# A change to a kernel

A Trainium2 kernel in raw Bass. Each change is traced through the code before it is run; then its result is given, and at the end why.

## The inputs

The reference program's inputs, by name, type and shape:

~~~text
x: float32 [16, 128, 128]
ctx_1024: float32 [16, 128, 128]
g_xattn: float32 [4]
g_ffn: float32 [4]
L0_xattn_W_proj: float32 [128, 128]
L0_xattn_b_proj: float32 [128]
L0_ffn_Wg: float32 [128, 8]
L0_ffn_W1: float32 [8, 128, 256]
L0_ffn_W2: float32 [8, 128, 256]
L0_ffn_W3: float32 [8, 256, 128]
L1_xattn_gamma_x: float32 [128]
L1_xattn_beta_x: float32 [128]
L1_xattn_gamma_l: float32 [128]
L1_xattn_beta_l: float32 [128]
L1_xattn_Wq: float32 [128, 512]
L1_xattn_Wkv: float32 [128, 1024]
L1_xattn_Wo: float32 [512, 128]
L1_ffn_router_w: float32 [16, 128]
L1_ffn_router_bias: float32 [16]
L1_ffn_up_proj: float32 [16, 128, 64]
L1_ffn_gate_proj: float32 [16, 128, 64]
L1_ffn_down_proj: float32 [16, 64, 128]
L1_ffn_sh_gate: float32 [128, 128]
L1_ffn_sh_up: float32 [128, 128]
L1_ffn_sh_down: float32 [128, 128]
L2_xattn_W_q: float32 [128, 128]
L2_xattn_b_q: float32 [128]
L2_xattn_W_k: float32 [128, 128]
L2_xattn_b_k: float32 [128]
L2_xattn_W_v: float32 [128, 128]
L2_xattn_b_v: float32 [128]
L2_xattn_W_out: float32 [128, 128]
L2_xattn_b_out: float32 [128]
L2_ffn_W_r: float32 [128, 128]
L2_ffn_W_k: float32 [128, 128]
L2_ffn_W_v: float32 [128, 128]
L2_ffn_mu_r: float32 [128]
L2_ffn_mu_k: float32 [128]
L3_xattn_Wq: float32 [128, 128]
L3_xattn_bq: float32 [128]
L3_xattn_Wk: float32 [128, 128]
L3_xattn_bk: float32 [128]
L3_xattn_Wv: float32 [128, 128]
L3_xattn_bv: float32 [128]
L3_xattn_Wo: float32 [128, 128]
L3_xattn_bo: float32 [128]
L3_ffn_Wr: float32 [8, 128]
L3_ffn_W1: float32 [8, 512, 128]
L3_ffn_b1: float32 [8, 512]
L3_ffn_W2: float32 [8, 128, 512]
L3_ffn_b2: float32 [8, 128]
~~~

## The kernel

This version passes the check below. Parts that the changes do not touch are left out, as marked.

~~~python
import concourse.bass as bass
from concourse import mybir
from contextlib import ExitStack
import numpy as np
FP32 = mybir.dt.float32
BF16 = mybir.dt.bfloat16
FP32R = mybir.dt.float32r
U32 = mybir.dt.uint32
I32 = mybir.dt.int32
ALU = mybir.AluOpType
ACT = mybir.ActivationFunctionType
AX = mybir.AxisListType
B, T, D = 16, 128, 128
EPS = 1e-5
NH, DH = 16, 8
HG = 4
NG = NH // HG
# ... lines 18 to 20 left out
WINDOW = 64
MASKED = -1e30
# ... lines 23 to 26 left out
SHARE = B * T
REGIONS = (E0 + 1, E1 + 1)
LINE = D + 4
# ... lines 30 to 35 left out
CONSTS = [("ident", 128), ("cos", T), ("sin", T), ("headmask", HG), ("earlier", T), ("mirror", T),
# ... lines 37 to 52 left out
def split(ap, b):
    return ap.rearrange("p (a b) -> p a b", b=b)
def over(ap, n, axis):
    p, a = ap.shape
    return ap.unsqueeze(axis).broadcast_to([p, n, a] if axis == 1 else [p, a, n])
# ... lines 58 to 61 left out
def wait(eng, sem, value):
    if not isinstance(value, int) or value > 0:
        eng.wait_ge(sem, value)
def wait_apart(eng, k, sem, value):
    wait(eng, sem, value)
    if not isinstance(value, int):
        eng.sem_inc(k.passed, 1)
def walk(eng, stages):
    lags = [lag for _, lag in stages]
    for t in range(min(lags), max(lags) + B):
        for stage, lag in stages:
            if 0 <= t - lag < B:
                stage(t - lag, (t - lag) % 2)
# ... lines 75 to 105 left out
def set_up(nc, ctx, k, a):
    def sb(name, shape, dt=FP32):
        return ctx.enter_context(nc.sbuf_tensor(name, shape, dt))
# ... lines 109 to 118 left out
    k.maskb = sb("mask_bias", [128, 128 + 4 * T], BF16)
# ... lines 120 to 146 left out
    k.half = sb("half_and_eps", [128, 2])
    k.logits = sb("logits", [128, B, E1])
# ... lines 149 to 153 left out
    k.small = sb("small", [128, 256])
    k.bank = ctx.enter_context(nc.psum_tensor("banks", [128, 8, 512], FP32))
def scratch(nc, ctx, k):
    k.e, k.pT, k.work, k.mid = (ctx.enter_context(nc.sbuf_tensor(name, shape, FP32)) for name, shape in (
        ("exps", [128, 2, 2048]), ("probs_keymajor", [128, 2048]), ("work", [128, 8192]), ("mid", [128, 1280])))
def expert_tiles(k, hidden, n_experts, biased):
    t = Core()
    t.blocks = SHARE * 2 // T + n_experts - 1
    e, w, p = k.e[:, :, :].rearrange("p s n -> p (s n)"), k.work, k.pT
# ... lines 163 to 175 left out
def layer_norm_steps(nc, k, sem, st, mv, rstd):
# ... lines 177 to 181 left out
    def deviation(pool, s, n):
        wait(pool, sem.stats, n)
        nc.gpsimd.tensor_tensor(rstd[:, s, 0:1], mv[:, s, 1:2], k.half[:, 1:2], ALU.add).then_inc(sem.var_eps, 1)
        wait(pool, sem.var_eps, n)
        nc.gpsimd.tensor_tensor(rstd[:, s, 1:2], rstd[:, s, 0:1], k.half[:, 0:1], ALU.pow).then_inc(sem.rstd, 1)
    def normalise(dve, dst, src, s, n):
        wait(dve, sem.rstd, n)
        return nc.vector.tensor_scalar(dst, src, mv[:, s, 0:1], rstd[:, s, 1:2], ALU.subtract, ALU.mult)
    return statistics, deviation, normalise
def routing_steps(nc, k, s, ld, n, layer):
    def choose(dve, b):
        wait(dve, s.logits_out, b + 1)
        nc.vector.max(k.top8[:, b, :], k.logits[:, b, 0:n]).then_inc(s.top, 1)
        wait(dve, s.top, b + 1)
        nc.vector.max_index(k.topi[:, b, :], k.top8[:, b, :], k.logits[:, b, 0:n]).then_inc(s.top_index, 1)
# ... lines 197 to 199 left out
        nc.vector.tensor_tensor(k.pick[:, b % 2, :, 0:n], over(k.topi[:, b, 0:2], n, 2), over(k.count[:, 0:n], 2, 1),
                                ALU.is_equal).then_inc(s.pick, 1)
    def place(dve, b, ranks):
        wait(dve, s.ranked, b + 1)
        wait(dve, s.slots, b)
        nc.vector.tensor_tensor(k.prod[:, :, 0:n], k.pick[:, b % 2, :, 0:n], over(ranks, 2, 1),
                                ALU.mult).then_inc(s.picked, 1)
# ... lines 207 to 209 left out
    def rank(pe, b, ranks):
# ... lines 211 to 214 left out
        nc.tensor.matmul(ranks, k.ones[:, 0, :], k.hist[:, 0, 0:n], start=True, stop=False)
        nc.tensor.matmul(ranks, k.ones[:, 0, :], k.hist[:, 1, 0:n], start=False, stop=False)
        nc.tensor.matmul(ranks, k.ones[:, 1, :], k.pick[:, b % 2, 0, 0:n], start=False, stop=False)
        nc.tensor.matmul(ranks, k.ones[:, 1, :], k.pick[:, b % 2, 1, 0:n], start=False, stop=True).then_inc(s.ranked, 1)
# ... lines 219 to 233 left out
    def send(pool, b):
        wait(pool, s.slots, b + 1)
        wait(pool, s.xh2, b + 1)
# ... lines 237 to 245 left out
def line_free(dve, s, ld, layer, b):
    wait(dve, s.xT2, b + 1 - LINES)
# ... lines 248 to 250 left out
def late_steps(nc, k, s, ld, layer):
# ... lines 252 to 259 left out
    def add_late(dve, b):
        wait(dve, ld.late[b % 2], 32 * (B // 2 * layer + b // 2 + 1))
        for j in range(2):
            wait(dve, s.half, b + 1) if j else None
            nc.vector.scalar_tensor_tensor(k.x[:, b, :], k.late[:, b % 2, j, 0:D], k.shares[:, j, b:b + 1], k.x[:, b, :],
                                           ALU.mult, ALU.add).then_inc(s.late if j else s.half, 1)
# ... lines 266 to 274 left out
def load_block(nc, sems, k, a, ld):
# ... lines 276 to 279 left out
    with nc.Block() as block:
# ... lines 281 to 301 left out
        def _(pe):
            pe.wait_ge(ld.consts, 16)
            pe.wait_ge(ld.rows, 32)
            for b in range(B):
                if b % 4 == 0:
                    pe.wait_ge(ld.ctx[b // 4], 16)
                last = nc.tensor.transpose(k.bank[:, b // 4, (b % 4) * T:(b % 4 + 1) * T], k.ctx[:, b, :], c["ident"])
                if b % 4 == 3:
                    last.then_inc(s.transposed, 1)
# ... lines 311 to 327 left out
        def _(dve):
# ... lines 329 to 332 left out
            nc.vector.memset(k.half[:, 0:1], -0.5).then_inc(s.zeroed, 1)
            nc.vector.memset(k.half[:, 1:2], EPS).then_inc(s.zeroed, 1)
            dve.wait_ge(s.tanh, 1)
            dve.wait_ge(ld.consts, 16)
            nc.vector.tensor_copy(k.maskb[:, 0:128], c["ident"]).then_inc(s.ready, 1)
            nc.vector.tensor_copy(k.ones[:, 1, :], c["earlier"]).then_inc(s.ready, 1)
            nc.vector.tensor_copy(split(k.maskb[:, 128:], T), over(c["window"], HG, 1)).then_inc(s.ready, 1)
            dve.wait_ge(ld.rows, 32)
            for n, (name, gate) in enumerate((("b_proj", 0), ("b_out", 2), ("b3o", 3))):
                nc.vector.tensor_scalar(k.tgb[:, n, :], rows[name], k.tg[:, gate:gate + 1], None,
                                        ALU.mult).then_inc(s.ready, 1)
# ... lines 344 to 353 stand in the diff
    MA, MB, PT = 6, 7, 4
    w = k.work
    qT = split(w[:, 0:256], T)
    kx = w[:, 1024:2048].rearrange("p (s j t) -> p s j t", s=2, j=HG)
    vpad = w[:, 2048:3072].rearrange("p (s h c) -> p s h c", s=2, h=NH)
    xh = split(w[:, 3072:3328], D)
    xhT = split(w[:, 3328:3584], T)
    kT = split(w[:, 3584:3840], T)
    ctxs = split(w[:, 3840:4096], T)
    ots = w[:, 4096:4608]
    o = w[:, 4608:4736]
    oT = w[:, 4736:4864]
    xh2 = split(w[:, 4864:5120], D)
# ... lines 367 to 373 stand in the diff
    if w_gate is not None:
        routing_names(sems, tag, s)
        choose, place, rank, begin, count, mark, send = routing_steps(nc, k, s, ld, n_gate, 0)
        then = following(s)
    if project:
        s.half, s.late = sems.new(tag, "half late")
        fetch, add_late = late_steps(nc, k, s, ld, 1)
    stats1, dev1, norm1 = layer_norm_steps(nc, k, s1, *first)
    stats2, dev2, norm2 = layer_norm_steps(nc, k, s2, *second)
    with nc.Block() as block:
        @block.sync
        def _(sp):
            sems.clear_last(sp)
            if not project:
                half = SHARE // 128 * LINE // 2
                for part, region in enumerate([k.regions[0]] * REGIONS[0] + [k.regions[1]] * REGIONS[1]):
                    if part == E0 + 1:
# ... lines 391 to 394 left out
                    from_ = (part if part <= E0 else part - REGIONS[0]) * SHARE
                    lines = region[from_:from_ + SHARE, :].rearrange("(p q) d -> p (q d)", p=128)
                    for i in range(2):
                        sp.dma_start(lines[:, i * half:i * half + half],
                                     k.mid[:, 0:half]).then_inc(ld.empty[part > E0], 16)
                sp.dma_start(a.weight_tiles[3][:, :], a.weights[3][:, 2 * E1 * H1:]).then_inc(ld.weights[3], 16)
                for i, from_ in enumerate((E1 * H1, 0)):
                    sp.dma_start(k.experts1[:, :, i * H1:i * H1 + H1],
                                 split(a.weights[3][:, from_:from_ + E1 * H1], H1)).then_inc(ld.weights[3], 16)
                for half in range(2):
                    sp.dma_start(k.experts1[0:H1, :, 2 * H1:].rearrange("h (e two) d -> h e two d", two=2)[:, :, half, :],
                                 a.down[half].rearrange("e h d -> h e d")).then_inc(ld.weights[3], 16)
                for n in (4, 5):
                    sp.dma_start(a.weight_tiles[n][:, :], a.weights[n]).then_inc(ld.weights[n], 16)
# ... lines 409 to 429 stand in the diff
                if w_gate is not None:
                    wait(pe, s.logits_out, b - 1)
                    wait(pe, s.xs2, b - 1)
                for g in range(NG):
                    last = nc.tensor.transpose(bank[:, MB, g * 128:(g + 1) * 128], ots[:, g * 128:(g + 1) * 128],
                                               c["ident"])
# ... lines 436 to 442 stand in the diff
                            wait(pe, s.ots, b)
                        for j in range(HG):
                            h = g * HG + j
                            last = nc.tensor.transpose(bank[:, PT + g % 2, j * T:(j + 1) * T],
                                                       k.e[:, sl, h * T:(h + 1) * T], c["ident"])
                        last.then_inc(s.ptr, 1)
                return stage
            def out_T(b, sl):
                wait(pe, s.o, b + 1)
                nc.tensor.transpose(bank[:, MB, 0:T], o, c["ident"]).then_inc(s.oTp, 1)
            def next_T(b, sl):
                wait(pe, s.xh2, b + 1)
                wait(pe, s.added, min(b + 2, B) if isinstance(b, int) else b + 2)
                if w_gate is not None:
                    wait(pe, s.logits_out, b)
                wait(pe, s.xs2, b)
                nc.tensor.transpose(bank[:, MB, 256:256 + T], k.line[:, b % LINES, 0, 0:D], c["ident"]).then_inc(s.xT2, 1)
            def ranks(b, sl):
                wait(pe, s.q, min(b + 7, B))
                rank(pe, b, bank[:, MA, 256:256 + n_gate])
            def in_T(b, sl):
                wait(pe, s.xh, b + 1)
                wait(pe, s.q, b)
                if project:
                    wait(pe, s.kT, b)
# ... lines 468 to 470 left out
                nc.tensor.transpose(bank[:, MA, 0:T], xh[:, sl, :], c["ident"]).then_inc(s.xTp, 1)
            def pv(b, sl):
                wait(pe, s.pT, b * NG + NG)
                wait(pe, s.vpad, b + 1)
                for g in range(NG):
                    for j in range(HG):
                        h = g * HG + j
                        last = nc.tensor.matmul(bank[32 * j:32 * j + 32, PT, g * T:(g + 1) * T], vpad[:, sl, h, :],
                                                k.pT[:, h * T:(h + 1) * T], start=True, stop=True)
                last.then_inc(s.pv, 1)
            def out(b, sl):
                wait(pe, s.oT, b + 1)
                nc.tensor.matmul(bank[:, MB, 128:256], oT, w_out, start=True, stop=True).then_inc(s.out, 1)
            def logits(b, sl):
                wait(pe, s.xs2, b + 1)
                nc.tensor.matmul(bank[:, MB, 384:384 + n_gate], xs2[:, sl, :], w_gate,
                                 start=True, stop=True).then_inc(s.logits, 1)
            def qkv(b, sl):
                wait(pe, s.xhT, b + 1)
                wait(pe, s.ctxs, b + 1)
                nc.tensor.matmul(bank[:, MA, 128:256], k.w["wq2"], xhT[:, sl, :], start=True, stop=True)
# ... lines 492 to 502 stand in the diff
        def _(dve):
            nc.vector.memset(vpad, 0.0).then_inc(s.padded, 1)
            dve.wait_ge(s.padded, 1)
# ... lines 506 to 523 stand in the diff
                heads = split(bank[:, MB, :], 32)
                nc.vector.reciprocal(rc, heads[:, :, DH:DH + 1].rearrange("p h o -> p (h o)")).then_inc(s.recip, 1)
                wait(dve, s.recip, b + 1)
                wait(dve, s.oTp, b)
                nc.vector.tensor_tensor(split(o, DH), heads[:, :, 0:DH], over(rc, DH, 2), ALU.mult).then_inc(s.o, 1)
            def add(b, sl):
                wait(dve, s.out, b + 1)
                wait(dve, s.biased, b + 1)
                nc.vector.scalar_tensor_tensor(at(k.x, b), bank[:, MB, 128:256], tg, at(k.x, b), ALU.mult,
                                               ALU.add).then_inc(s.added, 1)
            def stats_in(b, sl):
# ... lines 535 to 538 left out
                stats1(dve, at(k.x, b), sl, b + 1, s.xh)
            def norm_in(b, sl):
                wait(dve, s.xTp, b - 1)
                norm1(dve, xh[:, sl, :], at(k.x, b), sl, b + 1).then_inc(s.xh, 1)
            def stats_out(b, sl):
                wait(dve, s.added, b + 1)
                stats2(dve, at(k.x, b), sl, b + 1, s.xh2)
            def norm_out(b, sl):
                line_free(dve, s, ld, 0, b)
                norm2(dve, k.line[:, b % LINES, :, 0:D], over(k.x[:, b, :], 2, 1), sl, b + 1).then_inc(s.xh2, 1)
            def chosen(b, sl):
                choose(dve, b)
            def placed(b, sl):
                place(dve, b, bank[:, MA, 256:256 + n_gate])
            def values(b, sl):
# ... lines 554 to 564 stand in the diff
        def _(pool):
            pool.wait_ge(s.padded, 2)
            def dev_in(b, sl):
                dev1(pool, sl, b + 1)
                if project:
                    wait_apart(pool, k, s.qkv, b - 1)
                    nc.gpsimd.tensor_copy(ctxs[:, sl, :], at(k.ctxT, b)).then_inc(s.ctxs, 1)
            def bias(b, sl):
                wait_apart(pool, k, s.xh, b + 1)
                nc.gpsimd.tensor_tensor(at(k.x, b), at(k.x, b), tgb, ALU.add).then_inc(s.biased, 1)
            def dev_out(b, sl):
                dev2(pool, sl, b + 1)
# ... lines 577 to 583 stand in the diff
            def spread_values(b, sl):
                if project:
                    wait(pool, s.v, b + 1)
                wait_apart(pool, k, s.pv, b - 1)
                nc.gpsimd.tensor_copy(vpad[:, sl, :, 0:DH], split(at(vtok, b), DH)).then_inc(s.vpad, 1)
            def counted(b, sl):
                if b < B - 1:
                    count(pool, b)
            def sent(b, sl):
                if b == 0:
                    pool.wait_ge(ld.empty[0], 32 * (E0 + 1))
                send(pool, b)
            def fetched(b, sl):
                fetch(pool, b)
            if not project:
                begin(pool)
            walk(pool, [(fetched, -1), (dev_in, 0), (spread_values, 3), (spread_keys, 1), (bias, 4)]
                 if project else
                 [(dev_out, 7), (counted, 8), (spread_values, 5), (bias, 4), (spread_keys, 1), (sent, 8),
                  (dev_in, 0)])
            if not project:
# ... lines 605 to 613 stand in the diff
                    if g == 0:
                        wait(act, s.pv, b)
                    nc.scalar.activation(k.pT[:, g * 512:(g + 1) * 512], bank[:, PT + g % 2, :], ACT.Copy).then_inc(s.pT, 1)
            def out_T(b, sl):
                wait(act, s.oTp, b + 1)
                wait(act, s.out, b)
                nc.scalar.activation(oT, bank[:, MB, 0:T], ACT.Copy).then_inc(s.oT, 1)
            def next_T(b, sl):
                wait(act, s.xT2, b + 1)
                wait(act, s.logits, b - 1)
                nc.scalar.activation(xs2[:, sl, :], bank[:, MB, 256:256 + T], ACT.Copy).then_inc(s.xs2, 1)
            def in_T(b, sl):
                wait(act, s.xTp, b + 1)
                wait(act, s.qkv, b - 1)
                nc.scalar.activation(xhT[:, sl, :], bank[:, MA, 0:T], ACT.Copy).then_inc(s.xhT, 1)
            def queries(b, sl):
                if project:
                    wait(act, s.qkv, b + 1)
                    wait(act, s.keys, b - 1)
                    nc.scalar.activation(kT[:, sl, :], bank[:, MA, 256:384], ACT.Identity,
# ... lines 634 to 640 stand in the diff
                    nc.scalar.activation(qT[:, sl, :], bank[:, MA, 0:T], ACT.Copy).then_inc(s.q, 1)
            def outputs(b, sl):
                wait(act, s.pv, b + 1)
                wait(act, s.otr, b)
                nc.scalar.activation(ots, bank[:, PT, :], ACT.Copy).then_inc(s.ots, 1)
            def logits(b, sl):
# ... lines 647 to 655 stand in the diff
    s = Semaphores()
    (s.ch, s.lh, s.v, s.inT, s.q, s.k_ctx, s.k_lat, s.exp, s.scores, s.k1, s.kvT, s.k2, s.t1, s.k3, s.t2,
     s.q1, s.v1, s.norm, s.pT, s.oT, s.ptr, s.pv, s.added, s.logits_out, s.out, s.xh2, s.xs2, s.xT2,
     s.logits, s.inv, s.max, s.nmax, s.xh, s.kept) = sems.new("a1", """
        ch lh v inT q k_ctx k_lat exp scores k1 kvT k2 t1 k3 t2 q1 v1 norm pT oT ptr pv added logits_out
        out xh2 xs2 xT2 logits inv max nmax xh kept""")
    c, cols, bank, w = k.c, k.cols, k.bank, k.work
    MA, MB, PT = 6, 7, 4
    qT = w[:, 0:1024].rearrange("p (s h t) -> p s h t", s=2, h=L1P)
    kT = w[:, 2048:4096].rearrange("p (s h t) -> p s h t", s=2, h=L1P)
    v = w[:, 4096:6144].rearrange("p (s i n) -> p s i n", s=2, i=2)
# ... lines 667 to 670 left out
    ch, xh, lh, xh2, xs2 = (split(m[:, n * 256:(n + 1) * 256], 128) for n in range(5))
    mx = split(k.small[:, 0:16], L1H)
    nmx = split(k.small[:, 16:32], L1H)
    sums = split(k.small[:, 32:48], L1H)
    inv = split(k.small[:, 48:64], L1H)
# ... lines 676 to 679 left out
    s.half, s.late = sems.new("a1", "half late")
    fetch, add_late = late_steps(nc, k, s, ld, 0)
    stats_c, dev_c, norm_c = layer_norm_steps(nc, k, sc, *norm_scratch(k.small, 64))
    stats_x, dev_x, norm_x = layer_norm_steps(nc, k, sx, *norm_scratch(k.small, 96))
    stats_l, dev_l, norm_l = layer_norm_steps(nc, k, sl2, *norm_scratch(k.small, 128))
    stats_o, dev_o, norm_o = layer_norm_steps(nc, k, so, *norm_scratch(k.small, 160))
    tg = k.tg[:, 1:2]
    SCALE = L1D ** -0.5
    with nc.Block() as block:
# ... lines 689 to 693 left out
        def _(pe):
            def in_T(b, sl):
# ... lines 696 to 700 left out
            def scores(half):
                def stage(b, sl):
                    wait(pe, s.q, b + 1)
                    wait(pe, s.k_ctx, b + 1)
                    wait(pe, s.k_lat, b + 1)
                    wait(pe, s.exp, L1H * b - (L1H // 2 if half == 0 else 0))
                    for p in range(2 * half, 2 * half + 2):
                        for par in range(2):
                            rows_ = slice(64 * par, 64 * par + 64)
                            last = nc.tensor.matmul(bank[:, 2 * half + par, (p % 2) * 256:(p % 2) * 256 + 256],
                                                    qT[rows_, sl, p, :], kT[rows_, sl, p, :], start=True, stop=True)
                    last.then_inc(s.scores, 1)
                return stage
            def project(weight, part, done, gate):
                def stage(b, sl):
                    gate(b)
                    for p in range(L1P):
                        last = nc.tensor.matmul(bank[:, MA, p * T:(p + 1) * T], k.w[weight][:, p * 128:(p + 1) * 128],
                                                kvT[:, sl, part * T:(part + 1) * T], start=True, stop=True)
                    last.then_inc(done, 1)
                return stage
# ... lines 722 to 725 left out
            def values(i):
                def stage(b, sl):
                    wait(pe, s.q, b + 1) if i == 0 else wait(pe, s.v, 2 * b + 1)
                    nc.tensor.matmul(bank[:, MA, :], kvT[:, sl, i * T:(i + 1) * T], k.w["wv1"], start=True,
                                     stop=True).then_inc(s.v1, 1)
                return stage
            def probs(g0):
                def stage(b, sl):
                    for g in range(g0, g0 + 2):
                        wait(pe, s.norm, b * L1H + 2 * g + 2)
                        wait(pe, s.pT, b * 4 + (g - 1))
                        if g == 0:
                            wait(pe, s.oT, b)
                        for j in range(4):
                            n = g * 4 + j
                            last = nc.tensor.transpose(bank[:, PT + g % 2, j * T:(j + 1) * T],
                                                       k.e[:, sl, n * T:(n + 1) * T], c["ident"])
                        last.then_inc(s.ptr, 1)
                return stage
            def pv(b, sl):
                wait(pe, s.pT, b * 4 + 4)
                wait(pe, s.v, 2 * b + 2)
                for p in range(L1P):
                    for i in range(2):
                        for par in range(2):
                            h = 2 * p + par
                            n = 4 * (p // 2) + 2 * par + p % 2
                            last = nc.tensor.matmul(bank[64 * par:64 * par + 64, PT, p * T:(p + 1) * T],
                                                    v[:, sl, i, h * L1D:(h + 1) * L1D],
                                                    k.pT[:, (2 * n + i) * T:(2 * n + i + 1) * T], start=i == 0, stop=i == 1)
                last.then_inc(s.pv, 1)
            def out(b, sl):
                wait(pe, s.oT, b + 1)
                wait(pe, s.added, b)
                wait(pe, s.logits_out, b - 1)
                wait(pe, s.picked, b - 2)
                for p in range(L1P):
                    last = nc.tensor.matmul(bank[:, MB, 0:D], oT[:, p * 128:(p + 1) * 128],
                                            k.w["wo1"][:, p * D:(p + 1) * D], start=p == 0, stop=p == L1P - 1)
                last.then_inc(s.out, 1)
            def next_T(b, sl):
                wait(pe, s.xh2, b + 1)
                wait(pe, s.added, min(b + 2, B) if isinstance(b, int) else b + 2)
                wait(pe, s.logits_out, b)
                wait(pe, s.xs2, b)
                wait(pe, s.picked, b - 1)
                nc.tensor.transpose(bank[:, MB, 128:256], k.line[:, b % LINES, 0, 0:D], c["ident"]).then_inc(s.xT2, 1)
            def logits(b, sl):
                wait(pe, s.xs2, b + 1)
                wait(pe, s.logits_out, b)
                nc.tensor.matmul(bank[:, MB, 256:256 + E1], xs2[:, sl, :], k.w["wg1"], start=True,
                                 stop=True).then_inc(s.logits, 1)
            def ranks(b, sl):
                wait(pe, s.logits_out, min(b + 2, B))
# ... lines 780 to 784 left out
            walk(pe, [(out, 4), (k_ctx, 1), (probs(0), 3), (k_rot, 1), (probs(2), 3), (next_T, 5), (k_lat, 1),
                      (logits, 5), (query, 1), (pv, 3), (values(0), 1), (ranks, 6), (scores(0), 1), (values(1), 1),
                      (scores(1), 1), (in_T, 0), (shared, 7)])
            then.tensor(pe)
        @block.vector
        def _(dve):
            def normalise(b, sl):
                wait(dve, s.exp, L1H * b + L1H)
                nc.vector.reciprocal(inv[:, sl, :], sums[:, sl, :]).then_inc(s.inv, 1)
                wait(dve, s.inv, b + 1)
                for h in range(L1H):
                    part = k.e[:, sl, h * 256:(h + 1) * 256]
                    nc.vector.tensor_scalar(part, part, inv[:, sl, h:h + 1], None, ALU.mult).then_inc(s.norm, 1)
            def rope_cos(b, sl):
                wait(dve, s.k1, b + 1)
                wait(dve, s.k_ctx, b)
                nc.vector.tensor_tensor(split(t1, T), split(bank[:, MA, :], T), over(c["cos"], L1P, 1),
                                        ALU.mult).then_inc(s.t1, 1)
            def rope_sin(b, sl):
                wait(dve, s.k2, b + 1)
                nc.vector.tensor_tensor(split(t2, T), split(bank[:, MA, :], T), over(c["sin"], L1P, 1),
                                        ALU.mult).then_inc(s.t2, 1)
            def maximum(b, sl):
                wait(dve, s.scores, 2 * b + 2)
                wait(dve, s.exp, L1H * (b - 1))
                nc.vector.tensor_reduce(mx[:, sl, :], bank[:, 0:4, :].rearrange("p g (j t) -> p (g j) t", j=2), AX.X,
                                        ALU.max).then_inc(s.max, 1)
                wait(dve, s.max, b + 1)
                nc.vector.tensor_scalar(nmx[:, sl, :], mx[:, sl, :], -SCALE, None, ALU.mult).then_inc(s.nmax, 1)
            def values(b, sl):
                wait(dve, s.v1, 2 * b + 1)
                wait(dve, s.pv, b - 1)
                nc.vector.tensor_copy(v[:, sl, 0, :], bank[:, MA, :]).then_inc(s.v, 1)
            def add(b, sl):
                wait(dve, s.out, b + 1)
                wait(dve, s.xh, b + 1)
                nc.vector.scalar_tensor_tensor(at(k.x, b), bank[:, MB, 0:D], tg, at(k.x, b), ALU.mult,
                                               ALU.add).then_inc(s.added, 1)
            def stats_in(b, sl):
                add_late(dve, b)
                stats_x(dve, at(k.x, b), sl, b + 1, s.xh)
                stats_c(dve, at(k.ctx, b), sl, b + 1, s.ch)
            def norm_in(b, sl):
                wait(dve, s.lh, b - 1)
                norm_x(dve, xh[:, sl, :], at(k.x, b), sl, b + 1).then_inc(s.xh, 1)
                wait(dve, s.inT, b - 1)
                norm_c(dve, ch[:, sl, :], at(k.ctx, b), sl, b + 1).then_inc(s.ch, 1)
                wait(dve, s.xh, b + 1)
                stats_l(dve, xh[:, sl, :], sl, b + 1, s.lh)
            def norm_latent(b, sl):
                wait(dve, s.inT, b - 1)
                norm_l(dve, lh[:, sl, :], xh[:, sl, :], sl, b + 1).then_inc(s.lh, 1)
            def stats_out(b, sl):
                wait(dve, s.added, b + 1)
                stats_o(dve, at(k.x, b), sl, b + 1, s.xh2)
            def norm_out(b, sl):
                line_free(dve, s, ld, 1, b)
                norm_o(dve, k.line[:, b % LINES, :, 0:D], over(k.x[:, b, :], 2, 1), sl, b + 1).then_inc(s.xh2, 1)
            def chosen(b, sl):
                choose(dve, b)
            def placed(b, sl):
                place(dve, b, bank[:, MB, 320:320 + E1])
            def logits(b, sl):
                wait(dve, s.logits, b + 1)
                nc.vector.tensor_tensor(at(k.logits, b)[:, 0:E1], bank[:, MB, 256:256 + E1], k.rows["router_bias"],
                                        ALU.add).then_inc(s.logits_out, 1)
# ... lines 851 to 853 left out
            walk(dve, [(rope_cos, 2), (norm_out, 6), (chosen, 7), (rope_sin, 2), (maximum, 3), (logits, 6),
                       (norm_in, 1), (stats_in, 0), (values, 2), (stats_out, 5), (placed, 7), (norm_latent, 1),
# ... lines 856 to 858 left out
        def _(pool):
# ... lines 860 to 866 left out
            def rope_add(b, sl):
                wait(pool, s.t1, b + 1)
                wait(pool, s.t2, b + 1)
                wait(pool, s.scores, 2 * (b - 1))
                nc.gpsimd.tensor_tensor(kT[:, sl, :, 0:T], split(t1, T), split(t2, T), ALU.add).then_inc(s.k_ctx, 1)
            def keep(b, sl):
                wait_apart(pool, k, s.xs2, b + 1)
                nc.gpsimd.tensor_copy(at(k.xT, b), xs2[:, sl, :]).then_inc(s.kept, 1)
# ... lines 875 to 883 left out
            walk(pool, [(counted, 9), (dev_out, 7), (rope_add, 3), (sent, 9), (dev_latent, 2), (keep, 7),
# ... lines 885 to 887 left out
        def _(act):
            def in_T(b, sl):
                wait(act, s.inT, b + 1)
                wait(act, s.v1, 2 * (b - 1))
                for i, (gamma, beta) in enumerate((("gamma_x", "beta_x"), ("gamma_l", "beta_l"))):
                    last = nc.scalar.activation(kvT[:, sl, i * T:(i + 1) * T], bank[:, MA, i * T:(i + 1) * T], ACT.Identity,
                                                scale=cols[gamma], bias=cols[beta])
                last.then_inc(s.kvT, 1)
            def probs(g0):
                def stage(b, sl):
                    for g in range(g0, g0 + 2):
                        wait(act, s.ptr, b * 4 + (g + 1))
                        if g == 0:
                            wait(act, s.pv, b)
                        nc.scalar.activation(k.pT[:, g * 512:(g + 1) * 512], bank[:, PT + g % 2, :],
                                             ACT.Copy).then_inc(s.pT, 1)
                return stage
            def k_lat(b, sl):
                wait(act, s.k3, b + 1)
                wait(act, s.scores, 2 * (b - 1))
                nc.scalar.activation(kT[:, sl, :, T:2 * T], split(bank[:, MA, :], T), ACT.Copy).then_inc(s.k_lat, 1)
            def query(b, sl):
                wait(act, s.q1, b + 1)
                wait(act, s.scores, 2 * (b - 1))
                nc.scalar.activation(qT[:, sl, :, :], split(bank[:, MA, :], T), ACT.Copy).then_inc(s.q, 1)
            def exps(b, sl):
                wait(act, s.nmax, b + 1)
                wait(act, s.ptr, 4 * (b - 1))
                wait(act, s.inv, b - 1)
                for h in range(L1H):
                    nc.scalar.activation(k.e[:, sl, h * 256:(h + 1) * 256],
                                         bank[:, h // 2, (h % 2) * 256:(h % 2) * 256 + 256], ACT.Exp,
                                         bias=nmx[:, sl, h:h + 1], scale=SCALE,
                                         accum_out=sums[:, sl, h:h + 1]).then_inc(s.exp, 1)
            def next_T(b, sl):
                wait(act, s.xT2, b + 1)
                wait(act, s.kept, b - 1)
                wait(act, s.logits, b - 1)
                nc.scalar.activation(xs2[:, sl, :], bank[:, MB, 128:256], ACT.Copy).then_inc(s.xs2, 1)
            def outputs(b, sl):
                wait(act, s.pv, b + 1)
                wait(act, s.out, b)
                nc.scalar.activation(oT, bank[:, PT, :], ACT.Copy).then_inc(s.oT, 1)
            def values(b, sl):
                wait(act, s.v1, 2 * b + 2)
                wait(act, s.pv, b - 1)
# ... lines 934 to 937 left out
            walk(act, [(k_lat, 1), (query, 1), (exps, 2), (values, 1), (outputs, 3), (in_T, 0), (probs(0), 2),
                       (probs(2), 2), (next_T, 4), (shared, 6)])
            then.scalar(act)
def expert_layer(nc, sems, k, tag, a, ld, layer, n, hidden, gated, ups, downs, gate, loaded, routed, table_bank):
# ... lines 942 to 955 left out
    bank, nb = k.bank, tile.blocks
# ... lines 957 to 971 left out
    def registers(kind, ap, top):
        _, values = nc.values_load_multi_w_load_instructions(ap, engines=(kind,), min_val=0, max_val=top,
                                                             skip_runtime_bounds_check_because=why)
        return values
# ... lines 976 to 978 left out
    def sync(sp):
# ... lines 980 to 984 left out
        rows_ = []
        def load(m):
            if m % 8 == 0:
                c8 = min(8, nb - m)
                rows_.extend(registers(mybir.EngineType.SP, row_i[:, m:m + c8], REGIONS[layer % 2] * SHARE - T))
# ... lines 990 to 993 left out
            sp.dma_start(tile.got[:, m % RING, :], region[bass.ds(rows_[m], T), :]).then_inc(got[m % RING], 16)
        def store(m):
            sp.wait_ge(s.y_out, m + 1)
            sp.dma_start(region[bass.ds(rows_[m], T), 0:D], tile.y[:, m % RING, :]).then_inc(ld.stored[m % RING], 16)
# ... lines 998 to 1014 left out
    def shared_down(pe, q):
# ... lines 1016 to 1018 left out
        for i in range(4):
            last = nc.tensor.matmul(bank[:, 5 + q % 2, i * D:(i + 1) * D], tile.hidT[:, q % 2, i * T:(i + 1) * T],
# ... lines 1021 to 1053 left out
    def tensor(pe):
# ... lines 1055 to 1057 left out
        for i, part in enumerate(picks):
            last = nc.tensor.matmul(count_at, part, k.ones[:, 0, 0:1], start=i == 0, stop=i == 3)
# ... lines 1060 to 1093 left out
        def hidden_T(m):
# ... lines 1095 to 1097 left out
            for i in range(chunks):
                last = nc.tensor.transpose(bank[:, 4 + m % 2, i * T:(i + 1) * T],
                                           tile.hid[:, m % 2, i * 128:(i + 1) * 128], k.c["ident"])
            last.then_inc(s.hT, 1)
        def down(m):
# ... lines 1103 to 1105 left out
            for i in range(chunks):
                last = nc.tensor.matmul(bank[:, 6 + m % 2, 0:D], tile.hidT[:, m % 2, i * T:(i + 1) * T],
# ... lines 1108 to 1124 left out
    def scalar(act):
# ... lines 1126 to 1140 left out
        def hidden_T(m):
# ... lines 1142 to 1151 left out
            for i in range(chunks):
                last = nc.scalar.activation(tile.hidT[:, m % 2, i * T:(i + 1) * T], bank[:, 4 + m % 2, i * T:(i + 1) * T],
# ... lines 1154 to 1167 left out
        else:
            act.wait_ge(s.share, SHARE_ALL)
            for q in range(4):
                act.wait_ge(both[q], 16)
                for j in range(2):
                    for i in range(2):
                        b = 4 * q + 2 + i
                        nc.scalar.activation(tile.both[:, b, j, :], tile.both[:, b, j, :], ACT.Copy,
                                             scale=k.shares[:, j, b:b + 1]).then_inc(s.scaled, 1)
    def vector(dve):
# ... lines 1178 to 1200 left out
        part = lambda j: k.top8[:, :, j:j + 1].rearrange("p b o -> p (b o)")
# ... lines 1202 to 1296 left out
def receptance_layer(nc, sems, k):
    s = Semaphores()
    (s.xh, s.xs, s.xT, s.xr, s.xk, s.kr, s.rk, s.ka, s.tt, s.kv, s.cleared, s.pk, s.sg, s.pr, s.added) = sems.new("f2", """
        xh xs xT xr xk kr rk ka tt kv cleared pk sg pr added""")
    c, cols, bank, w = k.c, k.cols, k.bank, k.work
    xh = split(w[:, 0:256], D)
# ... lines 1303 to 1307 left out
    with nc.Block() as block:
# ... lines 1309 to 1312 left out
        def _(pe):
            def in_T(b, sl):
# ... lines 1315 to 1329 left out
        def _(act):
            act.wait_ge(s.cleared, 1)
            def in_T(b, sl):
# ... lines 1333 to 1356 left out
        def _(dve):
            def stats_in(b, sl):
                stats(dve, at(k.x, b), sl, b + 1, s.xh)
            def norm_in(b, sl):
# ... lines 1361 to 1386 left out
def correlation_block(nc, sems, k, scratch_g, scratch_c):
# ... lines 1388 to 1393 left out
    c, cols, bank, w = k.c, k.cols, k.bank, k.work
    xh, xhT, qT, kT, ctxs = (split(w[:, 256 * n:256 * (n + 1)], 128) for n in range(5))
# ... lines 1396 to 1406 left out
    with nc.Block() as block:
        @block.tensor
        def _(pe):
            def in_T(b, sl):
# ... lines 1411 to 1427 left out
            for b in range(B):
                last = nc.tensor.matmul(bank[0:B, 6, 0:T], c["column"][:, B - 1 - b:2 * B - 1 - b], skew[:, b, :],
# ... lines 1430 to 1442 left out
        def _(act):
            def in_T(b, sl):
# ... lines 1445 to 1480 left out
        def _(dve):
            def stats_in(b, sl):
                stats(dve, at(k.x, b), sl, b + 1, s.xh)
            def norm_in(b, sl):
# ... lines 1485 to 1489 left out
            def values(b, sl):
# ... lines 1491 to 1532 left out
def roll_block(nc, sems, k, ld, following):
    s = Semaphores()
    (s.xs2, s.vs, s.vm, s.agg_out, s.agg, s.added, s.out, s.xh2, s.xT2, s.logits_out, s.logits) = sems.new("r3", """
        xs2 vs vm agg_out agg added out xh2 xT2 logits_out logits""")
    c, bank, w = k.c, k.bank, k.work
    vtok = w[:, 2048:4096].rearrange("p (b d) -> p b d", b=B)
    circ = k.pT[:, :].rearrange("p (b t) -> p b t", b=B)
    vs, agg, xh2, xs2 = (split(w[:, 256 * n:256 * (n + 1)], 128) for n in range(4))
# ... lines 1541 to 1547 left out
    with nc.Block() as block:
# ... lines 1549 to 1567 left out
        def _(pe):
# ... lines 1569 to 1579 left out
            def next_T(b, sl):
# ... lines 1581 to 1584 left out
            def ranks(b, sl):
                wait(pe, s.xs2, min(b + 2, B))
                rank(pe, b, bank[:, 5 - sl, 256:256 + E3])
            def logits(b, sl):
# ... lines 1589 to 1594 left out
        def _(act):
# ... lines 1596 to 1603 left out
            def next_T(b, sl):
# ... lines 1605 to 1607 left out
            def logits(b, sl):
# ... lines 1609 to 1618 left out
        def _(dve):
# ... lines 1620 to 1623 left out
            def stats_out(b, sl):
                wait(dve, s.added, b + 1)
                stats(dve, at(k.x, b), b % 4, b + 1, so.var_eps)
            def norm_out(b, sl):
# ... lines 1628 to 1633 left out
            def chosen(b, sl):
# ... lines 1635 to 1643 left out
            def placed(b, sl):
# ... lines 1645 to 1648 left out
def flamingo_layers(nc, a, out, until=8):
    ctx = ExitStack()
    with ctx:
# ... lines 1652 to 1658 left out
        ld.ctx = [ctx.enter_context(nc.semaphore(f"dma_ctx_{n}")) for n in range(4)]
# ... lines 1660 to 1708 left out
    return np.ascontiguousarray(np.concatenate(arrays, axis=1))
def shape_constants():
# ... lines 1711 to 1719 left out
    consts = [np.eye(128), cos, sin, (p % 32) // DH == np.arange(HG)[None, :], p < t, (p + t) % 128 == 0, column,
              np.full((128, B), 1.0 / B), np.where(np.abs(p - t) > WINDOW, MASKED, 0.0), np.tile(np.arange(E0, 0, -1.0), (128, 1)), np.tile(np.arange(E1, 0, -1.0), (128, 1)),
# ... lines 1722 to 1724 left out
def kernel(**inputs):
# ... lines 1726 to 1753 left out
    arrays = {"x": i["x"], "ctx": i["ctx_1024"], "rows": np.concatenate(rows), "cols": cat(COLS, cols), "consts": consts,
              "down": i["L1_ffn_down_proj"].reshape(E1 // 2, 2, H1, D).transpose(1, 0, 2, 3),
              "b2_3": np.tile(i["L3_ffn_b2"], (B, 1))}
# ... lines 1757 to 1770 left out
~~~

## The check

Each version is built for the chip and then run in the instruction-level simulator with its race detector on. The run must end, and the outputs must be finite and agree with the reference within bounds. A version can fail by a data race, a semaphore race, a deadlock, NaN or inf, wrong values, a read of memory that it has not written, or a refusal by the build. The simulator fills memory that was never written with NaN and refuses most reads of bytes that still belong to an earlier tile.

## Change 1, to the kernel above

~~~diff
--- before.py
+++ after.py
@@ -344,10 +344,10 @@
             nc.vector.tensor_scalar(k.omu[:, :], k.cols_t[:, 6:8], -1.0, 1.0, ALU.mult, ALU.add).then_inc(s.ready, 1)
 def small_head_attention(nc, sems, k, tag, src, masked, project, w_out, tg, tgb, w_gate, n_gate, ld, a, following=None):
     s = Semaphores()
-    (s.q, s.keys, s.shifted, s.scores, s.ots, s.added, s.logits_out, s.xs2, s.otr, s.exp, s.pT, s.ptr,
+    (s.q, s.keys, s.nmax, s.scores, s.ots, s.added, s.logits_out, s.xs2, s.otr, s.exp, s.pT, s.ptr,
      s.o, s.oTp, s.xh2, s.xT2, s.xh, s.kT, s.v, s.xTp, s.vpad, s.pv, s.oT, s.out, s.logits, s.xhT,
      s.ctxs, s.qkv, s.max, s.recip, s.biased, s.padded, s.kept) = sems.new(tag, """
-        q keys shifted scores ots added logits_out xs2 otr exp pT ptr o oTp xh2 xT2 xh kT v xTp vpad pv
+        q keys nmax scores ots added logits_out xs2 otr exp pT ptr o oTp xh2 xT2 xh kT v xTp vpad pv
         oT out logits xhT ctxs qkv max recip biased padded kept""")
     c, cols = k.c, k.cols
     bank = k.bank
@@ -367,7 +367,9 @@
     xs2 = split(w[:, 5120:5376], T)
     vtok = w[:, 5376:5376 + B * D].rearrange("p (b d) -> p b d", b=B) if project else k.ctx
     mx = split(k.small[:, 0:2 * NH], NH)
+    nmx = split(k.small[:, 128:128 + 2 * NH], NH)
     rc = k.small[:, 32:48]
+    SCALE = float(1 / np.sqrt(DH))
     first = norm_scratch(k.small, 64)
     second = norm_scratch(k.small, 96)
     s1, s2 = norm_names(sems, tag + "_in"), norm_names(sems, tag + "_out")
@@ -409,21 +411,19 @@
                 then.sync(sp)
         @block.tensor
         def _(pe):
-            def scores(first):
-                def stage(b, sl):
-                    wait(pe, s.q, b + 1)
-                    wait(pe, s.keys, b + 1)
-                    wait(pe, s.shifted, b * 2 + (first // 2 - 1))
-                    if masked:
-                        for g in range(first, first + 2):
-                            nc.tensor.matmul(bank[:, g, :], k.maskb[:, 0:128], k.maskb[:, 128:], start=True, stop=False)
-                    for g in range(first, first + 2):
-                        rows_ = slice(32 * g, 32 * g + 32)
-                        last = nc.tensor.matmul(bank[:, g, :], qT[rows_, sl, :],
-                                                kx[rows_, sl, :, :].rearrange("p j t -> p (j t)"),
-                                                start=not masked, stop=True)
-                    last.then_inc(s.scores, 1)
-                return stage
+            def scores(b, sl):
+                wait(pe, s.q, b + 1)
+                wait(pe, s.keys, b + 1)
+                wait(pe, s.exp, b * 2)
+                if masked:
+                    for g in range(NG):
+                        nc.tensor.matmul(bank[:, g, :], k.maskb[:, 0:128], k.maskb[:, 128:], start=True, stop=False)
+                for g in range(NG):
+                    rows_ = slice(32 * g, 32 * g + 32)
+                    last = nc.tensor.matmul(bank[:, g, :], qT[rows_, sl, :],
+                                            kx[rows_, sl, :, :].rearrange("p j t -> p (j t)"),
+                                            start=not masked, stop=True)
+                last.then_inc(s.scores, 1)
             def output_transpose(b, sl):
                 wait(pe, s.ots, b + 1)
                 wait(pe, s.added, b)
@@ -436,7 +436,7 @@
                 last.then_inc(s.otr, 1)
             def probs(first):
                 def stage(b, sl):
-                    wait(pe, s.exp, b + 1)
+                    wait(pe, s.exp, b * 2 + (first // 2 + 1))
                     for g in range(first, first + 2):
                         wait(pe, s.pT, b * NG + (g - 1))
                         if g == 0:
@@ -492,11 +492,11 @@
                 nc.tensor.matmul(bank[:, MA, 256:384], k.w["wk2"], ctxs[:, sl, :], start=True, stop=True)
                 nc.tensor.matmul(bank[:, MA, 384:512], ctxs[:, sl, :], k.w["wv2"], start=True, stop=True).then_inc(s.qkv, 1)
             pe.wait_ge(ld.weights[4 if project else 0], 16)
-            walk(pe, [(out_T, 5), (scores(0), 2), (qkv, 1), (out, 5), (pv, 4), (scores(2), 2),
+            walk(pe, [(out_T, 5), (scores, 2), (qkv, 1), (out, 5), (pv, 4),
                   (probs(0), 3), (output_transpose, 4), (probs(2), 3), (in_T, 0)]
                  if project else
-                 [(scores(0), 1), (in_T, 0), (logits, 6), (probs(0), 3), (output_transpose, 4), (probs(2), 3),
-                  (ranks, 6), (out_T, 4), (scores(2), 1), (out, 4), (pv, 3), (next_T, 5)])
+                 [(scores, 1), (in_T, 0), (logits, 6), (probs(0), 3), (output_transpose, 4), (probs(2), 3),
+                  (ranks, 6), (out_T, 4), (out, 4), (pv, 3), (next_T, 5)])
             if not project:
                 then.tensor(pe)
         @block.vector
@@ -506,18 +506,14 @@
             nc.vector.memset(vpad[:, :, :, DH:DH + 1], 1.0).then_inc(s.padded, 1)
             def maximum(half):
                 def stage(b, sl):
-                    wait(dve, s.scores, b * 2 + (half + 1))
-                    nc.vector.tensor_reduce(mx[:, sl, 8 * half:8 * half + 8],
+                    part = slice(8 * half, 8 * half + 8)
+                    wait(dve, s.scores, b + 1)
+                    wait(dve, s.exp, b * 2 - 2)
+                    nc.vector.tensor_reduce(mx[:, sl, part],
                                             bank[:, 2 * half:2 * half + 2, :].rearrange("p g (j t) -> p (g j) t", j=HG),
                                             AX.X, ALU.max).then_inc(s.max, 1)
-                return stage
-            def shift(half):
-                def stage(b, sl):
                     wait(dve, s.max, b * 2 + (half + 1))
-                    wait(dve, s.ptr, b * NG - NG)
-                    nc.vector.tensor_tensor(split(k.e[:, sl, 1024 * half:1024 * half + 1024], T),
-                                            bank[:, 2 * half:2 * half + 2, :].rearrange("p g (j t) -> p (g j) t", j=HG),
-                                            over(mx[:, sl, 8 * half:8 * half + 8], T, 2), ALU.subtract).then_inc(s.shifted, 1)
+                    nc.vector.tensor_scalar(nmx[:, sl, part], mx[:, sl, part], -SCALE, None, ALU.mult).then_inc(s.nmax, 1)
                 return stage
             def divide(b, sl):
                 wait(dve, s.otr, b + 1)
@@ -554,11 +550,11 @@
                 wait(dve, s.qkv, b + 1)
                 wait(dve, s.q, b + 1)
                 nc.vector.tensor_tensor(at(vtok, b), bank[:, MA, 384:512], k.rows["b_v"], ALU.add).then_inc(s.v, 1)
-            walk(dve, [(shift(1), 4), (norm_in, 1), (stats_in, 0), (maximum(0), 3), (add, 6), (shift(0), 3),
-                  (values, 2), (maximum(1), 3), (divide, 5)]
+            walk(dve, [(norm_in, 1), (stats_in, 0), (maximum(0), 3), (maximum(1), 3), (add, 6),
+                  (values, 2), (divide, 5)]
                  if project else
-                 [(norm_out, 8), (stats_in, 0), (add, 7), (maximum(1), 4), (stats_out, 7), (shift(1), 4),
-                  (chosen, 8), (maximum(0), 3), (divide, 6), (norm_in, 1), (shift(0), 3), (placed, 8)])
+                 [(norm_out, 8), (stats_in, 0), (add, 7), (maximum(0), 3), (maximum(1), 3), (stats_out, 7),
+                  (chosen, 8), (divide, 6), (norm_in, 1), (placed, 8)])
             if not project:
                 then.vector(dve)
         @block.gpsimd
@@ -577,7 +573,7 @@
             def spread_keys(b, sl):
                 if project:
                     wait(pool, s.kT, b + 1)
-                wait_apart(pool, k, s.scores, b * 2 - 2)
+                wait_apart(pool, k, s.scores, b - 1)
                 keys = kT[:, sl, :] if project else at(k.ctxT, b)
                 nc.gpsimd.tensor_tensor(kx[:, sl, :, :], over(keys, HG, 1), over(c["headmask"], T, 2),
                                         ALU.mult).then_inc(s.keys, 1)
@@ -605,9 +601,16 @@
                 then.gpsimd(pool)
         @block.scalar
         def _(act):
-            def exps(b, sl):
-                wait(act, s.shifted, b * 2 + 2)
-                nc.scalar.activation(k.e[:, sl, :], k.e[:, sl, :], ACT.Exp, scale=float(1 / np.sqrt(DH))).then_inc(s.exp, 1)
+            def exps(half):
+                def stage(b, sl):
+                    wait(act, s.nmax, b * 2 + (half + 1))
+                    wait(act, s.ptr, b * NG - NG)
+                    for h in range(8 * half, 8 * half + 8):
+                        last = nc.scalar.activation(k.e[:, sl, h * T:(h + 1) * T],
+                                                    bank[:, h // HG, (h % HG) * T:(h % HG + 1) * T], ACT.Exp,
+                                                    bias=nmx[:, sl, h:h + 1], scale=SCALE)
+                    last.then_inc(s.exp, 1)
+                return stage
             def probs_out(b, sl):
                 for g in range(NG):
                     wait(act, s.ptr, b * NG + (g + 1))
@@ -634,7 +637,7 @@
                                          bias=cols["b_k"]).then_inc(s.kT, 1)
                 else:
                     wait(act, s.xTp, b + 1)
-                wait(act, s.scores, b * 2 - 2)
+                wait(act, s.scores, b - 1)
                 if project:
                     nc.scalar.activation(qT[:, sl, :], bank[:, MA, 128:256], ACT.Identity, bias=cols["b_q"]).then_inc(s.q, 1)
                 else:
@@ -647,9 +650,9 @@
                 wait_apart(act, k, s.logits, b + 1)
                 nc.scalar.activation(at(k.logits, b)[:, 0:n_gate], bank[:, MB, 384:384 + n_gate],
                                      ACT.Copy).then_inc(s.logits_out, 1)
-            walk(act, [(queries, 1), (outputs, 4), (probs_out, 3), (in_T, 0), (out_T, 4), (exps, 2)]
+            walk(act, [(queries, 1), (outputs, 4), (probs_out, 3), (in_T, 0), (out_T, 4), (exps(0), 2), (exps(1), 2)]
                  if project else
-                 [(out_T, 5), (exps, 3), (next_T, 6), (outputs, 4), (queries, 0), (logits, 6), (probs_out, 3)])
+                 [(out_T, 5), (exps(0), 2), (exps(1), 2), (next_T, 6), (outputs, 4), (queries, 0), (logits, 6), (probs_out, 3)])
             if not project:
                 then.scalar(act)
 def latent_attention(nc, sems, k, ld, following):
~~~

### Trace

1. Hunks in order.
 - Names: `s.shifted` becomes `s.nmax`; the name count is unchanged.
 - Scratch: `nmx` takes `k.small[:, 128:160]`; `SCALE` is 1/sqrt(8).
 - PE `scores`: two half stages become one stage over banks 0-3, waiting for `s.exp` >= 2b and adding one to `s.scores` per b.
 - PE `probs`: waits for 2b+1 or 2b+2 on `s.exp`.
 - PE walks: `scores(2)` is gone.
 - DVE: `shift` is gone; `maximum` gains an `s.exp` wait and a `tensor_scalar` into `nmx`. The DVE walks are reordered.
 - Pool `spread_keys` and ACT `queries`: the `s.scores` wait becomes b-1.
 - ACT `exps`: two halves of 8 activations from PSUM into `k.e`; lag 2 in both walks.

2. Names and space. Does any printed line still use `s.shifted`? Its increment was in `shift` and its waits in `scores` and `exps`; all are replaced. The latent block, which also passes its `s` to following code, has no `shifted`, so shared following code cannot depend on that name. `nmx` spans columns 128-159. `mx` holds 0-31 and `rc` 32-47. The norm scratches start at 64 and 96, and the latent block places the same scratch at 64, 96, 128 and 160, so one fits in 32 columns. The second therefore ends by 128, and nothing overlaps.

3. Operand legality. An activation reads fp32 PSUM and writes fp32 SBUF with a `[128,1]` bias, the form the latent `exps` also uses. In `bank[:, h // HG, (h % HG) * T:...]`, h=0..7 covers banks 0,1 and h=8..15 covers banks 2,3, each slice 128 columns. The destination `h*T` ends at 2048. The DVE multiply stays in SBUF.

4. Arithmetic. The old value was exp(SCALE*(x-max)); the new one is exp(SCALE*x + nmx) with nmx = -SCALE*max. `mx` column 8*half+4g+j matches h. A masked score near -1e30 scales to about -3.5e29, and exp gives 0. The values agree up to rounding.

5. Bank reuse in 0-3. b=0: `scores` skips a wait of 0 and increments to 1. `maximum(0)` waits for 1 and reduces banks 0,1; `s.max`=1, then `s.nmax`=1. `exps(0)` may start on banks 0,1 while `maximum(1)` reads banks 2,3: different banks, so no collision of the kind the Trainium skill's PSUM page describes for two engines on one bank. `exps(1)` waits for `nmax` 2. `s.exp` reaches 2, and `scores(1)` waits for exactly 2. Are the reductions ordered before that rewrite? Each is behind its `s.max` wait, then `nmax`, then exp, so the chain closes. b=15: `scores` waits for 30, while `maximum` waits for scores 16 and exp 28.

6. Counter order. Both `maximum` halves have lag 3 and adjacent places, so increments come as half 0, half 1 for each b; `s.max` thresholds 2b+1 and 2b+2 match. The two `exps` stages are adjacent too. The increment sits on the last of eight activations, and the ScalarE queue is strict FIFO, so it covers the seven before it.

7. Slots of `mx` and `nmx`. For b=2 in slot 0, `wait(dve, s.exp, b * 2 - 2)` asks for 2: both halves of b=0 are done, hence its `nmx` reads, and through `nmax` its `mx` read. For b=15 the value 28 covers b=13. Same-slot overwrites are ordered.

8. Slots of `k.e`. The removed DVE wait on `ptr` moved to ACT: `wait(act, s.ptr, b * NG - NG)`. For b=2 it is 4, all transposes of b=0. `probs(0)` at b=0 waits for exp 1 and reads heads 0-7 while `exps(1)` writes the upper half; `probs(2)` waits for 2. No overlap.

9. `kx` and `qT`. With one `scores` increment per b, b-1 means `scores` through b-2 finished. At b=2 the wait is 1, covering b=0 in the same slot. The old 2b-2 counted halves and meant the same.

10. Score accumulation. Each mask matmul starts its own bank and the row-tile matmul continues that bank, so no `start` clears another group. The four row tiles go to four banks, so different tiles do not share one.

11. Could the unmasked order (`not project`) deadlock? At tick u, ACT runs out_T(u-5), exps(u-2), next_T(u-6), outputs(u-4), queries(u), then logits and probs_out. `exps(u-2)` needs `maximum(u-2)`, at DVE tick u+1, which needs scores(u-2), first on PE at tick u-1. Ahead of it on DVE are norm_out(u-7), stats_in(u+1) and add(u-6); add needs out(u-6) from PE tick u-2. PE out_T(u-5), late in tick u-1, needs divide(u-5), after `maximum` in the same DVE tick, which needs the earlier otr(u-5). chosen(u-7) before it needs logits from earlier in PE tick u-1. next_T(u-6) needs norm_out(u-6) and add(u-5), at DVE tick u+2, and the latter follows PE out(u-5), already issued. Then scores(u-1) needs exp(u-2). No edge points forward.

12. First and last trips. `ranks(0)` asks for q >= 7; queries(6) follows in_T(6), earlier in PE tick 6, behind scores(5), which needs exps(4) at the start of ACT tick 6. `min(b + 7, B)` handles the tail.

13. The `project` order. PE tick u: out_T(u-5), scores(u-2), qkv(u-1), out(u-5), pv(u-4), probs, otr(u-4), in_T(u). scores(u-2) needs exp(u-3), last in ACT tick u-1 after out_T(u-5), whose PE transpose precedes scores in tick u. `maximum(u-3)` at DVE tick u precedes divide(u-5) and needs scores(u-3) from PE tick u-1. probs(u-3) needs ots(u-4) in ACT tick u, behind queries(u-1), which needs qkv, already issued. keys(u-2) needs kT from the start of ACT tick u-1. This also makes progress.

14. Shared banks 4-7. MB keeps explicit waits: output_transpose on `added`, `logits_out`, `xs2`; out_T on `o`; out on `oT`; next_T on `added` and `xs2`. The bank 4/5 waits on `pT` and `ots` are unchanged. The hidden lines 468-470 before `in_T` are not judged.

15. Weighing. No printed line gives a fault. The riskiest new access is ACT reading banks 0-3 beside DVE reductions and the next PE write; `wait(act, s.nmax, b * 2 + (half + 1))` and `wait(pe, s.exp, b * 2)` close it. The residual risk is in unseen following code that reuses the scratch. The forecast is a pass.

Verdict before the run: it passes the check (chance of passing: 88 in 100).

### Result

The version passed the check.

## Why change 1 passed

A near version deadlocked:

~~~text
DeadlockException: Deadlock detected!
simulate(): machine quiescent with 24 timeline(s) still parked — deadlock:
  core 0 I-227: parked on SemWait { wait: SyncWait { sync_type: semaphore, id: 118, ant_name: Some("dma_lines_0"), wait_mode: sem_ge_imm, wait_value: Some(96), wait_reg: None }, receive_overhead_ns: 0 }
  core 0 I-3284: parked on SemWait { wait: SyncWait { sync_type: semaphore, id: 162, ant_name: Some("a0_scores"), wait_mode: sem_ge_imm, wait_value: Some(5), wait_reg: None }, receive_overhead_ns: 11 }
[cut]
~~~

From that version to this one:

~~~diff
--- before.py
+++ after.py
@@ -554,5 +554,5 @@
                   (values, 2), (divide, 5)]
                  if project else
-                 [(norm_out, 8), (stats_in, 0), (add, 7), (maximum(0), 2), (maximum(1), 2), (stats_out, 7),
+                 [(norm_out, 8), (stats_in, 0), (add, 7), (maximum(0), 3), (maximum(1), 3), (stats_out, 7),
                   (chosen, 8), (divide, 6), (norm_in, 1), (placed, 8)])
             if not project:
~~~

The riskiest place is queue order in the `not project` walks, now that `maximum` waits for a whole block's `scores`.

The near version gave `maximum` lag 2. On DVE, `maximum(0)` of b=4 then falls in tick 6, ahead of `divide` of b=0 (lag 6). It waits for `s.scores` >= 5, the increment of `scores` for b=4, which PE issues in tick 5. PE must first pass tick 4, where `out_T` of b=0 has `wait(pe, s.o, b + 1)`. Only that `divide` raises `s.o` to 1, and it sits behind the blocked `maximum`. The cycle closes. The message fits: `a0_scores` parked at 5, likely this `maximum`; the `dma_lines_0` wait is likely downstream.

With `(maximum(0), 3), (maximum(1), 3)`, DVE tick 6 holds `maximum` of b=3. It needs `scores` of b=3, issued at the head of PE tick 4, before `out_T` of b=0. So `divide` of b=0 runs, PE moves on, and b=4 is reduced in tick 7.

The deciding rule comes from the code and the message: each engine's program waits in order, so a wait must not stand ahead of the instruction that its producer needs. Reuse of banks 0-3 is held by `wait(pe, s.exp, b * 2)` and by `s.nmax` before `exps`.

The trace in hindsight. The forecast was right. Step 11 decided it: it placed `divide(u-5)` "after `maximum` in the same DVE tick" and `scores(u-2)` ahead of `out_T(u-5)` on PE. At u=5 that is `maximum` of b=3, `divide` of b=0 and `out_T` of b=0, exactly the spot where lag 2 fails.

Step 2 inferred the width of the norm scratch from its placements, since `norm_scratch` is not printed. Steps 11 and 13 rested on unprinted parts of `stats_in` and `line_free`, and step 14 left the hidden lines before `in_T` open. The pass settles those doubts for the simulator only; a chip was not run.

To carry over. When half-block stages are merged so that a consumer waits for the whole block, write out each engine's stage order per tick at the new lags. Check that no stage waiting on a producer stands ahead, in its own queue, of a stage that the producer's queue must have first.
